# A change to a kernel

A Trainium2 kernel in Tile for eight cores. Each change is traced through the code before it is run; then its result is given, and at the end why.

## The inputs

From the reference program:

~~~python
kernel_name = 'mk_macaron_d1_jaxref_r8_b209a5'
~~~

The reference program's inputs, by name, type and shape, before any split over the cores:

~~~text
L0_attn_hidden_states: bfloat16 [4, 256, 256]
L0_attn_Wq: bfloat16 [256, 256]
L0_attn_Wk: bfloat16 [256, 256]
L0_attn_Wv: bfloat16 [256, 256]
L0_attn_Wo: bfloat16 [256, 256]
L0_attn_learnable_bias: bfloat16 [32, 128]
L0_attn_softmax_offset: bfloat16 [32]
L0_ffn_gate_w: bfloat16 [64, 256]
L0_ffn_w_gate: bfloat16 [64, 256, 176]
L0_ffn_w_up: bfloat16 [64, 256, 176]
L0_ffn_w_down: bfloat16 [64, 176, 256]
L0_ffn_sw_gate: bfloat16 [256, 352]
L0_ffn_sw_up: bfloat16 [256, 352]
L0_ffn_sw_down: bfloat16 [352, 256]
~~~

## The kernel

This version passes the check below. Parts that the changes do not touch are left out, as marked.

~~~python
import numpy as np
import ml_dtypes
import concourse.bass as bass
from concourse import mybir
BF = mybir.dt.bfloat16
F32 = mybir.dt.float32
FR = mybir.dt.float32r
AF = mybir.ActivationFunctionType
OP = mybir.AluOpType
AX = mybir.AxisListType
ET = mybir.EngineType
BIG = 2048.0
NEG = -30000.0
ALL = ("core_a", "core_b", "hbm")
def input_shard_spec():
    return {
        "L0_ffn_w_gate": (ALL, None, None),
        "L0_ffn_w_up": (ALL, None, None),
# ... lines 19 to 23 left out
def _constants():
# ... lines 25 to 27 left out
    ceo = np.broadcast_to((t[None, :] >= 64), (128, 128)).astype(np.float32)
    coe = np.broadcast_to((t[:, None] < 64), (128, 128)).astype(np.float32)
    iota = np.broadcast_to(np.repeat(np.arange(32), 8)[None, :], (128, 256)).astype(np.float32)
# ... lines 31 to 37 left out
    mask4 = (((t // 8) % 4)[:, None] == np.arange(4)[None, :]) * (8.0 ** -0.5)
# ... lines 39 to 42 left out
    cf = np.concatenate([np.eye(128), (t % 32)[:, None], mask4, maske.reshape(128, 16)], 1).astype(np.float32)
    tok = np.stack([_core_tokens(r) for r in range(8)])
    a2 = np.zeros((8, 128, 8, 256), np.float32)
    rope = np.zeros((8, 128, 512), np.float32)
    inv = 1.0 / 10000.0 ** (np.arange(4, dtype=np.float32) / 4)
    for r in range(8):
        cols = np.concatenate([tok[r], tok[r ^ 1]])
        for q in range(8):
            a2[r, :, q, :] = (tok[q][:, None] < cols[None, :]) - BIG * (tok[q][:, None] == cols[None, :])
# ... lines 52 to 58 left out
    return cb, sel, cf, a2.reshape(8, 128, 2048).astype(bf), rope, tt.astype(bf)
def kernel(tc, ins, outs):
    nc = tc.nc
    groups = [list(range(8))]
    x_d, out = ins["L0_attn_hidden_states"], outs[0]
    cb_n, sel_n, cf_n, a2_n, rope_n, tt_n = _constants()
    cb_d, sel_d, cf_d = nc.inline_tensor(cb_n, "c_cb"), nc.inline_tensor(sel_n, "c_sel"), nc.inline_tensor(cf_n, "c_cf")
    a2_d, rope_d, tt_d = nc.inline_tensor(a2_n, "c_a2"), nc.inline_tensor(rope_n, "c_rope"), nc.inline_tensor(tt_n, "c_tt")
    tbl = nc.dram_tensor("bias_tbl", [8, 512, 4], BF)
    with tc.sbuf_pool(name="w", bufs=1) as wp, tc.sbuf_pool(name="s", bufs=1) as sp, \
            tc.psum_pool(name="pa", bufs=4) as pa, tc.psum_pool(name="pb", bufs=2) as pb, \
            tc.manual_schedule(engines={ET.PE, ET.DVE, ET.Activation, ET.Pool}):
        def ps():
            return pa.tile([128, 512], F32, name="ps")
        def ps2():
            return pb.tile([128, 1024], F32, name="ps2")
        x_all = wp.tile([128, 8, 256], BF, name="x_all")
        xv = x_d.rearrange("b (q p) h -> p b q h", q=4)
        xt = x_all[:].rearrange("p (b two) h -> p b two h", two=2)
# ... lines 78 to 86 stand in the diff
        nc.vector.memset(wz[:], 0.0)
        def warm(n):
            t = ps2()
            for i in range(n):
                nc.tensor.matmul(t[:, 0:512], wz[:, 0:128], wz[:], start=True, stop=True)
        warm(8)
        pid_s = nc.sync.snap(nc.sync.partition_id())
        pid_v = nc.vector.snap(nc.vector.partition_id())
        half_s = nc.sync.snap(pid_s % 2)
        oth_v = nc.vector.snap((pid_v // 2) * 2 + ((pid_v % 2) * -1 + 1))
        ident, tri, ones, ceo, coe = (cb[:, 128 * i:128 * i + 128] for i in range(5))
        iota, comb = cb[:, 640:896], cb[:4, 896:898]
        identf, cvec, mask4, maske = cf[:, 0:128], cf[:, 128:129], cf[:, 129:133], cf[:, 133:149]
        nc.sync.dma_start(out=cf[:], in_=cf_d[:, :])
# ... lines 101 to 120 stand in the diff
        nc.sync.dma_start(out=swdb[:], in_=ins["L0_ffn_sw_down"].rearrange("(c p) i -> p c i", c=4))
        rope = wp.tile([128, 512], F32, name="rope")
        nc.sync.dma_start(out=rope[:], in_=rope_d[bass.ds(pid_s, 1), :, :].rearrange("a p c -> p (a c)"))
        offb = wp.tile([128, 32], BF, name="offb")
        nc.sync.dma_start(out=offb[:], in_=ins["L0_attn_softmax_offset"][None, :].broadcast_to([128, 32]))
        mhalf = wp.tile([128, 8], F32, name="mhalf")
        nc.gpsimd.memset(mhalf[:], -0.5)
        bigt = wp.tile([128, 1], F32, name="bigt")
# ... lines 129 to 131 left out
        for j in range(3):
            pf = wp.tile([128, 1024], F32, name="pf%d" % j)
            pl_ = wp.tile([128, 1024], BF, name="pl%d" % j)
            nc.gpsimd.memset(pf[:, 0:256], 0.0)
            nc.gpsimd.memset(pl_[:, 0:256], 0.0)
            pfs.append(pf)
            pls.append(pl_)
# ... lines 139 to 146 stand in the diff
        nc.vector.tensor_scalar(out=gmean[:], in0=gsum[:], scalar1=1.0 / 256, scalar2=None, op0=OP.mult)
        gc = sp.tile([64, 256], F32, name="gc")
        nc.vector.tensor_scalar(out=gc[:], in0=gw[:], scalar1=gmean[:], scalar2=None, op0=OP.subtract)
        gch = sp.tile([64, 256], BF, name="gch")
        nc.vector.tensor_copy(out=gch[:], in_=gc[:])
        gcl = sp.tile([64, 256], BF, name="gcl")
        nc.vector.tensor_tensor(out=gcl[:], in0=gc[:], in1=gch[:], op=OP.subtract)
# ... lines 154 to 178 stand in the diff
                        nc.tensor.transpose(pg[:, hc, j, :], src[:, hc::2], ident[:64, :64])
# ... lines 180 to 192 stand in the diff
            for j, r in enumerate(order[q]):
                n = 0
                for hc in range(2):
# ... lines 196 to 228 stand in the diff
            nc.vector.bn_stats(out=st[:], in_=src)
            nc.vector.bn_aggr(out=mv[:], in_=st[:])
            rs = sp.tile([128, 1], F32, name="rs" + tag)
            rstd_into(rs[:], mv[:, 1:2], 1)
            nc.vector.tensor_scalar(out=dst, in0=src, scalar1=mv[:, 0:1], scalar2=rs[:], op0=OP.subtract, op1=OP.mult)
        def dispatch(mask, tag, fill=None):
            mown = sp.tile([128, 8, 8], BF, name="mown" + tag)
            nc.vector.tensor_copy(out=mown[:], in_=mask[:, :, bass.ds(pid_v * 8, 8)])
            pc = ps()
            pcv = pc[:, 0:64].rearrange("p (r e) -> p r e", r=8)
            pc4 = pc[:, 0:64].rearrange("p (b two e) -> p b two e", two=2, e=8)
            m4 = mown[:].rearrange("p (b two) e -> p b two e", two=2)
            mm = [(pcv, tri, mown[:]),
                  (pc4[:, :, 0, :], ceo, m4[:, :, 1, :]),
                  (pc4[:, :, 1, :], coe, m4[:, :, 0, :])]
            for s in range(1, 4):
                for h in range(2):
                    mm.append((pc4[:, s:4, :, :], ones, m4[:, 0:4 - s, h:h + 1, :].broadcast_to([128, 4 - s, 2, 8])))
            for i, (o, l, r) in enumerate(mm):
                nc.tensor.matmul(o, l, r, start=(i == 0), stop=(i == len(mm) - 1), skip_group_check=True)
            if fill is not None:
                fill()
# ... lines 251 to 257 stand in the diff
                nc.vector.tensor_tensor(out=D[:], in0=pos[:, 2 * q:2 * q + 2, :].unsqueeze(2).broadcast_to([128, 2, 32, 8]),
                                        in1=io.broadcast_to([128, 2, 32, 8]), op=OP.is_equal)
                Ds.append(D)
            return Ds
        def onehot_pos(mask, nt, tag):
            pc = ps()
            n = 128 * nt
            for r in range(8):
                nc.tensor.matmul(pc[:64, 0:n], mask[:, r, :], a2[:, r, 0:n], start=(r == 0), stop=(r == 7))
            posT = sp.tile([64, 256], BF, name="posT" + tag, tag="posT")
            nc.scalar.activation(out=posT[:, 0:n], in_=pc[:64, 0:n], func=AF.Identity, bias=bigt[:64])
            OT = sp.tile([128, 16, n], BF, name="OT" + tag, tag="OT")
            return posT, OT
        def onehot_part(posT, OT, nt, j_, on_act):
            n = 128 * nt
            per = 512 // n
            k, q = j_ // (8 // per), (j_ % (8 // per)) * per
            po = ps()
            for j in range(per):
                s = 2 * (q + j) + k
                nc.tensor.matmul(po[:, j * n:j * n + n], sel[:, 128 * s:128 * s + 128], posT[:, 0:n], start=True, stop=True)
            src = po[:]
            if on_act:
                rp = sp.tile([128, 512], BF, name="rp", bufs=2)
                nc.scalar.copy(out=rp[:], in_=po[:])
                src = rp[:]
            nc.vector.tensor_scalar(out=OT[:, 8 * k + q:8 * k + q + per, :], in0=src.rearrange("p (a b) -> p a b", a=per), scalar1=cvec, scalar2=None, op0=OP.is_equal)
        cs = wp.tile([128, 2, 352], F32, name="cs")
        def colsums():
            for k in range(2):
                pcs = ps()
                for hc in range(2):
                    for e4 in range(4):
                        nc.tensor.matmul(pcs[32 * e4:32 * e4 + 32, 0:352], ones[:, 0:32], wgu[:, :, 4 * k + e4, hc, :],
                                         start=(hc == 0), stop=(hc == 1), tile_position=(0, 32 * e4))
                nc.scalar.copy(out=cs[:, k, :], in_=pcs[:, 0:352])
        def experts(Ds, xsrc, stat, tag, fills):
            first = stat is not None
            gx = [ps(), ps()]
# ... lines 297 to 299 left out
            fills[0]()
            bT = [sp.tile([128, 256], BF, name="bT%s%d" % (tag, hc)) for hc in range(2)]
            for hc in range(2):
                f = nc.scalar.copy if hc else nc.vector.tensor_copy
                f(out=bT[hc][:].rearrange("p (e c) -> p e c", e=8), in_=gx[hc][:, 0:256].rearrange("p (c e) -> p e c", e=8))
            sl = None
            pl = ps()
            if first:
                psr = ps()
                for r in range(8):
# ... lines 310 to 316 stand in the diff
                sl = sp.tile([128, 2, 2], F32, name="sl")
                nc.vector.tensor_copy(out=sl[:], in_=ps4)
                hr = sp.tile([128, 2, 2], F32, name="hr")
                nc.vector.tensor_scalar(out=hr[:, :, 0], in0=sl[:, :, 1], scalar1=0.5, scalar2=None, op0=OP.mult)
                nc.vector.tensor_tensor(out=hr[:, :, 1], in0=sl[:, :, 1], in1=sl[:, :, 1], op=OP.mult)
            pgb = ps2()
            pgu = [pgb[:, 0:352], pgb[:, 512:864]]
            for k in range(2):
                for hc in range(2):
                    for e4 in range(4):
# ... lines 327 to 333 stand in the diff
                n = 0
                for hc in range(2):
                    for v in vs:
                        nc.tensor.matmul(pl3[:, k, :], bT[hc][:, 128 * k:128 * k + 128], gwT[:, hc, v, :], start=(n == 0), stop=(n == 2 * len(vs) - 1), skip_group_check=True)
                        n += 1
            hdt = F32 if first else BF
# ... lines 340 to 343 left out
            for k in range(2):
                if first:
                    tgu = sp.tile([128, 352], F32, name="tgu%d" % k)
                    gu.append((tgu[:, 0:176], tgu[:, 176:352]))
                else:
                    gu.append((pgu[k][:, 0:176], pgu[k][:, 176:352]))
            def fix(k, j):
                if first:
                    nc.vector.scalar_tensor_tensor(out=gu[k][j], in0=cs[:, k, 176 * j:176 * j + 176], scalar=sl[:, k, 0:1], in1=pgu[k][:, 176 * j:176 * j + 176], op0=OP.mult, op1=OP.add)
            def hidden(k):
                nc.vector.scalar_tensor_tensor(out=th[k][:], in0=th[k][:], scalar=1.0, in1=gu[k][0], op0=OP.add, op1=OP.mult)
                nc.vector.tensor_tensor(out=hid[k][:], in0=th[k][:], in1=gu[k][1], op=OP.mult)
            def turn(k):
                ph = pa.tile([128, 2, 128], hdt, name="ps")
                for ic in range(2):
                    nc.tensor.transpose(ph[:88, ic, :], hid[k][:, 88 * ic:88 * ic + 88], identf if first else ident)
                hT = [sp.tile([88, 2, 128], BF, name="hTh%s%d" % (tag, k))]
                nc.scalar.copy(out=hT[0][:], in_=ph[:88])
                if first:
                    hT.append(sp.tile([88, 2, 128], BF, name="hTl%d" % k))
                    nc.vector.tensor_tensor(out=hT[1][:], in0=ph[:88], in1=hT[0][:], op=OP.subtract)
                hTs.append(hT)
            fix(0, 0)
            fix(1, 0)
# ... lines 368 to 373 stand in the diff
            turn(0)
            mx = sp.tile([128, 2], F32, name="mx" + tag)
            nc.vector.tensor_reduce(out=mx[:], in_=pl3, axis=AX.X, op=OP.max, negate=True)
            if first:
                nc.vector.tensor_tensor(out=mx[:], in0=mx[:], in1=sl[:, :, 1], op=OP.mult)
            fills[2]()
# ... lines 380 to 382 left out
            for k in range(2):
                nc.scalar.activation(out=ex[:, k, :], in_=pl3[:, k, :], func=AF.Exp, bias=mx[:, k:k + 1], scale=sl[:, k, 1:2] if first else 1.0, accum_out=sm[:, k:k + 1])
            fills[3]()
            pk = sp.tile([128, 2, 8], F32, name="pk" + tag)
            nc.vector.tensor_tensor(out=pk[:], in0=ex[:, :, bass.ds(pid_v * 8, 8)], in1=maske.rearrange("p (k e) -> p k e", k=2), op=OP.mult)
# ... lines 388 to 390 left out
            nc.vector.tensor_tensor(out=wsl[:], in0=wsl[:], in1=sm[:], op=OP.mult)
            if first:
                nc.vector.tensor_tensor(out=wsl[:], in0=wsl[:], in1=hr[:, :, 1], op=OP.mult)
            ys = []
            for k in range(2):
                py = ps()
                n = 0
                for b in hTs[k]:
                    for ic in range(2):
                        for e4 in range(4):
                            nc.tensor.matmul(py[32 * e4:32 * e4 + 32, 0:256], b[:, ic, 32 * e4:32 * e4 + 32], wd[:, ic, 4 * k + e4, :],
# ... lines 402 to 404 left out
                nc.scalar.activation(out=y[:, 0:256], in_=py[:, 0:256], func=AF.Copy, scale=wsl[:, k:k + 1])
                if first:
                    nc.vector.scalar_tensor_tensor(out=y[:, 256:512], in0=py[:, 0:256], scalar=wsl[:, k:k + 1], in1=y[:, 0:256], op0=OP.mult, op1=OP.subtract)
                ys.append(y)
            return ys
        def gather(srcs, width, tag):
            alls = [sp.tile([128, 8, width], BF, name="all%s%d" % (tag, i)) for i in range(len(srcs))]
            with tc.collective(replica_groups=groups, shared_outs=[a[:] for a in alls], sems=len(srcs)) as cc:
                incs = []
                for a, s_, sem in zip(alls, srcs, cc.sems):
                    incs.append(cc.remote_dma_broadcast_einops(a[:], s_, remote_sem=sem, repeat="R p f -> S p R f"))
# ... lines 416 to 418 left out
        def shared_part(hs, xTs, n, c, pool=False):
            pg_ = ps()
            for j in range(2):
                i = 0
                for xT_ in xTs:
                    for hc in range(2):
                        nc.tensor.matmul(pg_[:88, j * n:j * n + n], swb[:, j, hc, 88 * c:88 * c + 88], xT_[:, hc, :], start=(i == 0), stop=(i == 2 * len(xTs) - 1))
                        i += 1
            th = sp.tile([88, 256], F32, name="sth", bufs=2)
            if pool:
                up = sp.tile([88, 256], F32, name="sup", bufs=2)
                nc.scalar.copy(out=up[:, 0:n], in_=pg_[:88, n:2 * n])
            nc.scalar.activation(out=th[:, 0:n], in_=pg_[:88, 0:n], func=AF.Tanh, scale=0.5)
            nc.vector.scalar_tensor_tensor(out=th[:, 0:n], in0=th[:, 0:n], scalar=1.0, in1=pg_[:88, 0:n], op0=OP.add, op1=OP.mult)
            if pool:
                nc.gpsimd.tensor_tensor(out=hs[:, c, :], in0=th[:, 0:n], in1=up[:, 0:n], op=OP.mult)
            else:
# ... lines 436 to 500 stand in the diff
                cc.wait_inc(sem, inc, acquire=[a[:]])
        ya = ya_t
        nc.sync.dma_start(out=tbl[:, 256:384, :].rearrange("g d m -> d g m"), in_=lbT[:].rearrange("d (g m) -> d g m", m=4))
        bt0 = wp.tile([128, 8, 128, 4], BF, name="bt0")
        bt1 = wp.tile([128, 8, 64, 4], BF, name="bt1")
        h1 = half_s * 128
        for o, dst, delta in (
            (0, bt0[0:64, :, 0:64, :], 0), (1, bt0[64:128, :, 0:64, :], h1 - 64),
            (0, bt0[0:64, :, 64:128, :], h1 * -1 + 192), (1, bt0[64:128, :, 64:128, :], 128),
            (0, bt1[0:64], 0), (1, bt1[64:128], h1 * -1 + 64),
        ):
            src = bass.AP(tensor=tbl, offset=(delta + 193) * 4, ap=[[4, 64], [2048, 8], [1, 256]])
            nc.sync.dma_start(out=dst.rearrange("p g i m -> p g (i m)"), in_=src)
        pcA = [ps(), ps()]
# ... lines 515 to 522 stand in the diff
        mv1 = sp.tile([128, 2, 2], F32, name="mv1")
        rs1 = sp.tile([128, 2], F32, name="rs1")
        def x1_in(i):
            nc.vector.scalar_tensor_tensor(out=x1[:, i, :], in0=pcA[i][:, 0:256], scalar=0.25, in1=xo[:, i, :], op0=OP.mult, op1=OP.add)
            st = sp.tile([128, 6], F32, name="st1%d" % i)
            nc.vector.bn_stats(out=st[:], in_=x1[:, i, :])
            nc.vector.bn_aggr(out=mv1[:, i, :], in_=st[:])
            rstd_into(rs1[:, i:i + 1], mv1[:, i, 1:2], 1)
# ... lines 531 to 539 stand in the diff
                nc.vector.tensor_tensor(out=kv(x1l[:])[:, hc, :, i, ::-1], in0=src[:, hc], in1=kv(x1h[:])[:, hc, :, i, ::-1], op=OP.subtract)
        warm(3)
        x1_in(0)
        x1_in(1)
        x1_norm(0)
        warm(1)
# ... lines 546 to 552 stand in the diff
        qr = sp.tile([128, 2, 2, 64], F32, name="qr")
        qe = sp.tile([128, 2, 128, 4], FR, name="qe")
        ksb = sp.tile([128, 2, 256], F32, name="ksb")
        kT = sp.tile([128, 2, 256], FR, name="kT")
        def proj(dc):
            pq = ps()
            pq4 = pq[:, 0:256].rearrange("p (v b t) -> p v b t", v=2, b=2)
            for v, W in enumerate((wT[:, 0], wR[:, 0])):
                n = 0
                for xh in (x1h, x1l):
                    for hc in range(2):
                        nc.tensor.matmul(pq4[:, v], W[:, hc, 128 * dc:128 * dc + 128], kv(xh[:])[:, hc, :, 0, ::-1], start=(n == 0), stop=(n == 3))
                        n += 1
            pk_ = ps()
            pk3 = pk_[:].rearrange("p (v t) -> p v t", v=2)
            for v, W in enumerate((wT[:, 1], wR[:, 1])):
                n = 0
                for xh in (x1h, x1l):
                    for hc in range(2):
                        nc.tensor.matmul(pk3[:, v, :], W[:, hc, 128 * dc:128 * dc + 128], xh[:, hc, :], start=(n == 0), stop=(n == 3))
# ... lines 573 to 580 stand in the diff
        def bias(u):
            ss[u] = s = ps2()
            nc.tensor.matmul(s[:, 512:1024], ident, bt0[:, u].rearrange("p i m -> p (i m)"), start=True, stop=False)
            nc.tensor.matmul(s[:, 256:512], ident, bt1[:, u].rearrange("p i m -> p (i m)"), start=True, stop=False)
        def scores(u):
            s, dc, g = ss[u], u // 4, u % 4
            rows = slice(32 * g, 32 * g + 32)
            qf = qe[rows, dc].rearrange("p i m -> p (i m)")
            nc.tensor.matmul(s[:, 512:1024], kT[rows, dc, 0:128], qf, start=False, stop=True, tile_position=(32 * g, 0))
            nc.tensor.matmul(s[:, 256:512], kT[rows, dc, 128:256], qf[:, 256:512], start=False, stop=True, tile_position=(32 * g, 0))
            pf, pl_ = pfs[u % 3], pls[u % 3]
            nc.scalar.activation(out=pf[:, 256:1024], in_=s[:, 256:1024], func=AF.Exp)
        def split(u):
            pf, pl_ = pfs[u % 3], pls[u % 3]
            hi = pf[:].bitcast(BF).rearrange("p (c two) -> p c two", two=2)[:, :, 1]
            nc.vector.tensor_tensor(out=pl_[:, 256:1024], in0=pf[:, 256:1024], in1=hi[:, 256:1024], op=OP.subtract)
        def values(u):
            dc, g = u // 4, u % 4
            pf, pl_ = pfs[u % 3], pls[u % 3]
            hi = pf[:].bitcast(BF).rearrange("p (c two) -> p c two", two=2)[:, :, 1]
            hi4 = hi.rearrange("p (k i m) -> p k i m", k=2, m=4)
            lo4 = pl_[:].rearrange("p (k i m) -> p k i m", k=2, m=4)
            for m in range(4):
                h = u * 4 + m
                o = po3[dc][:, 4 * g + m, :]
# ... lines 606 to 609 left out
        bias(0)
        bias(1)
        pv = ps()
        pv3 = pv[:].rearrange("p (k d) -> p k d", k=2)
        for k in range(2):
            n = 0
            for xh in (x1h, x1l):
                for hc in range(2):
# ... lines 618 to 625 stand in the diff
        pos_ = [ps(), ps()]
        po3 = [p[:, 0:288].rearrange("p (h c) -> p h c", c=18) for p in pos_]
        for u in range(8):
# ... lines 629 to 634 stand in the diff
                split(u + 1)
            values(u)
        den = sp.tile([128, 32], F32, name="den")
        ao = sp.tile([128, 32, 8], F32, name="ao")
        pta = ps()
        pta3 = pta[:, 0:256].rearrange("p (c s) -> p c s", c=2)
        aoT = sp.tile([128, 2, 128], FR, name="aoT")
        pw2 = ps()
        for dc in range(2):
            hh = slice(16 * dc, 16 * dc + 16)
            nc.vector.tensor_tensor(out=den[:, hh], in0=po3[dc][:, :, 8], in1=eoff[:, hh], op=OP.add)
            nc.vector.reciprocal(out=den[:, hh], in_=den[:, hh])
            nc.scalar.copy(out=ao[:, hh, :], in_=po3[dc][:, :, 9:17])
            nc.vector.tensor_tensor(out=ao[:, hh, :], in0=po3[dc][:, :, 0:8], in1=ao[:, hh, :], op=OP.add)
            nc.vector.tensor_tensor(out=ao[:, hh, :], in0=ao[:, hh, :], in1=den[:, hh].unsqueeze(2).broadcast_to([128, 16, 8]), op=OP.mult)
            nc.tensor.transpose(pta3[:, dc, :], ao[:, hh, :].rearrange("p h d -> p (h d)"), identf)
            nc.scalar.copy(out=aoT[:, dc], in_=pta3[:, dc])
            nc.tensor.matmul(pw2[:, 0:256], aoT[:, dc, :], woT[:, dc, :], start=(dc == 0), stop=(dc == 1))
        x2 = sp.tile([128, 256], F32, name="x2")
        nc.vector.tensor_tensor(out=x2[:], in0=x1[:, 0, :], in1=pw2[:, 0:256], op=OP.add)
# ... lines 655 to 658 left out
        ptu = ps()
        ptu3 = ptu[:, 0:256].rearrange("p (c s) -> p c s", c=2)
        for hc in range(2):
            nc.tensor.transpose(ptu3[:, hc, :], xn2[:, hc::2], identf)
        x2T = sp.tile([128, 2, 128], F32, name="x2T")
        nc.scalar.copy(out=x2T[:], in_=ptu3)
        pl2 = ps()
        for hc in range(2):
# ... lines 667 to 671 left out
        nc.scalar.copy(out=x2Tb[:], in_=x2T[:])
        hs2 = sp.tile([88, 4, 128], BF, name="hs2")
        for c in range(4):
            shared_part(hs2, [x2Tb], 128, c)
        warm(10)
        (xa,) = gather([pk2[:]], 320, "x2")
        maskB = xa[:, :, 256:320]
        hold = {}
        Db = dispatch(maskB, "b", lambda: hold.update(o=onehot_pos(maskB, 1, "b")))
        posT2, OT2 = hold["o"]
        y2 = experts(Db, lambda r, hc: xa[:, r, hc:256:2], None, "b",
                     [lambda: None, lambda: onehot_part(posT2, OT2, 1, 0, True), lambda: onehot_part(posT2, OT2, 1, 1, True), lambda: onehot_part(posT2, OT2, 1, 2, False)])
        onehot_part(posT2, OT2, 1, 3, False)
        warm(6)
        yb = gather([t[:] for t in y2], 256, "yb")
        pcB = ps()
        combine([pcB[:, 0:256]], OT2, yb, hs2, swdb, 1, 1)
        x3 = sp.tile([128, 256], BF, name="x3")
        nc.vector.scalar_tensor_tensor(out=x3[:], in0=pcB[:, 0:256], scalar=0.25, in1=x2[:], op0=OP.mult, op1=OP.add)
        (oa,) = gather([x3[:]], 256, "o")
        ov = out.rearrange("b (q p) h -> p b q h", q=4)
        ot = oa[:].rearrange("p (b two) h -> p b two h", two=2)
# ... lines 694 to 697 left out
~~~

## The check

Each version is built for the chip and then run in the instruction-level simulator with its race detector on. The run must end, and the outputs must be finite and agree with the reference within bounds. A version can fail by a data race, a semaphore race, a deadlock, NaN or inf, wrong values, a read of memory that it has not written, or a refusal by the build. The simulator fills memory that was never written with NaN and refuses most reads of bytes that still belong to an earlier tile. Tile gives a tile its slot at its first write; tiles of one tag take their slots in the order in which the code first writes them, while other ready work may be reordered; a deadlock over slots is found when the kernel is built.

## Change 1, to the kernel above

~~~diff
--- before.py
+++ after.py
@@ -78,9 +78,9 @@
         gw = wp.tile([64, 256], BF, name="gw")
         cb = wp.tile([128, 898], BF, name="cb")
         cf = wp.tile([128, 149], F32, name="cf")
+        nc.scalar.dma_start(out=gw[:], in_=ins["L0_ffn_gate_w"][:, :])
         nc.sync.dma_start(out=xt[0:64, :, 0, :], in_=xv[:, :, 0, :])
         nc.scalar.dma_start(out=xt[64:128, :, 0, :], in_=xv[:, :, 3, :])
-        nc.sync.dma_start(out=gw[:], in_=ins["L0_ffn_gate_w"][:, :])
         nc.sync.dma_start(out=xt[0:64, :, 1, :], in_=xv[:, :, 1, :])
         nc.sync.dma_start(out=xt[64:128, :, 1, :], in_=xv[:, :, 2, :])
         wz = wp.tile([128, 512], BF, name="wz")
@@ -101,20 +101,20 @@
         lb = wp.tile([32, 128], BF, name="lb")
         nc.sync.dma_start(out=lb[:], in_=ins["L0_attn_learnable_bias"][:, :])
         nc.sync.dma_start(out=tbl[:, :, :], in_=tt_d[:, :, :])
+        swb = wp.tile([128, 2, 2, 352], BF, name="swb")
+        nc.sync.dma_start(out=swb[:, 0], in_=ins["L0_ffn_sw_gate"].rearrange("(p c) i -> p c i", c=2))
+        nc.sync.dma_start(out=swb[:, 1], in_=ins["L0_ffn_sw_up"].rearrange("(p c) i -> p c i", c=2))
+        wgu = wp.tile([128, 2, 8, 2, 176], BF, name="wgu")
+        for j, nm in enumerate(("L0_ffn_w_gate", "L0_ffn_w_up")):
+            nc.sync.dma_start(out=wgu[:, j].rearrange("p e c i -> p e (c i)"), in_=ins[nm].rearrange("e (p c) i -> p e (c i)", c=2))
+        a2 = wp.tile([128, 8, 256], BF, name="a2")
+        nc.sync.dma_start(out=a2[:], in_=a2_d[bass.ds(pid_s, 1), :, :].rearrange("a p (r c) -> p (a r) c", r=8))
         wqkvo = wp.tile([128, 4, 2, 256], BF, name="wqkvo")
         for i, nm in enumerate(("Wq", "Wk", "Wv", "Wo")):
             nc.sync.dma_start(out=wqkvo[:, i], in_=ins["L0_attn_" + nm].rearrange("(c p) i -> p c i", c=2))
-        wgu = wp.tile([128, 2, 8, 2, 176], BF, name="wgu")
-        for j, nm in enumerate(("L0_ffn_w_gate", "L0_ffn_w_up")):
-            nc.sync.dma_start(out=wgu[:, j].rearrange("p e c i -> p e (c i)"), in_=ins[nm].rearrange("e (p c) i -> p e (c i)", c=2))
         wd = wp.tile([88, 2, 8, 256], BF, name="wd")
         for ic in range(2):
             nc.sync.dma_start(out=wd[:, ic], in_=ins["L0_ffn_w_down"].rearrange("e (c p) h -> c p e h", c=2)[ic])
-        swb = wp.tile([128, 2, 2, 352], BF, name="swb")
-        nc.sync.dma_start(out=swb[:, 0], in_=ins["L0_ffn_sw_gate"].rearrange("(p c) i -> p c i", c=2))
-        nc.sync.dma_start(out=swb[:, 1], in_=ins["L0_ffn_sw_up"].rearrange("(p c) i -> p c i", c=2))
-        a2 = wp.tile([128, 8, 256], BF, name="a2")
-        nc.sync.dma_start(out=a2[:], in_=a2_d[bass.ds(pid_s, 1), :, :].rearrange("a p (r c) -> p (a r) c", r=8))
         sel = wp.tile([64, 2048], BF, name="sel")
         nc.sync.dma_start(out=sel[:], in_=sel_d[:, :])
         swdb = wp.tile([88, 4, 256], BF, name="swdb")
@@ -139,8 +139,7 @@
         va = wp.tile([128, 2, 32, 18], BF, name="va")
         nc.gpsimd.memset(va[:, :, :, 8:9], 1.0)
         def rstd_into(dst, var, n):
-            nc.gpsimd.tensor_scalar(out=dst, in0=var, scalar1=1e-5, scalar2=None, op0=OP.add)
-            nc.gpsimd.tensor_tensor(out=dst, in0=dst, in1=mhalf[:, 0:n], op=OP.pow)
+            nc.gpsimd.scalar_tensor_tensor(out=dst, in0=var, scalar=1e-5, in1=mhalf[:, 0:n], op0=OP.add, op1=OP.pow)
         gsum = sp.tile([64, 1], F32, name="gsum")
         nc.vector.reduce_sum(gsum[:], gw[:], axis=AX.X)
         gmean = sp.tile([64, 1], F32, name="gmean")
@@ -154,25 +153,41 @@
         maskA = sp.tile([128, 8, 64], BF, name="maskA")
         top8 = sp.tile([128, 8, 8], F32, name="top8")
         mvx = sp.tile([128, 8, 2], F32, name="mvx")
-        sx = sp.tile([128, 2, 2], F32, name="sx")
-        nmx = sp.tile([128, 2], F32, name="nmx")
+        sx = sp.tile([128, 4, 2], F32, name="sx")
+        nmx = sp.tile([128, 4], F32, name="nmx")
         sv = sp.tile([128, 8, 2], F32, name="sv")
         xT = sp.tile([128, 2, 4, 2, 128], BF, name="xT")
         sve = sv[:].rearrange("p (b two) v -> p two b v", two=2)
+        mve = mvx[:].rearrange("p (b two) v -> p two b v", two=2)
+        scr = sp.tile([128, 256], F32, name="scr", bufs=2)
+        xo = sp.tile([128, 2, 256], BF, name="xo")
+        so = sp.tile([128, 2, 3], F32, name="so")
+        sxo = sp.tile([128, 2, 2], F32, name="sxo")
+        xn = sp.tile([128, 2, 256], F32, name="xn")
+        xs = sp.tile([128, 2, 2, 256], BF, name="xs")
+        xnh = sp.tile([128, 2, 256], BF, name="xnh")
+        xnl = sp.tile([128, 2, 256], BF, name="xnl")
         def xstat(*rs):
             for r in rs:
                 st = sp.tile([128, 6], F32, name="stx", bufs=2)
                 nc.vector.bn_stats(out=st[:], in_=x_all[:, r, :])
                 nc.vector.bn_aggr(out=mvx[:, r, :], in_=st[:])
-        mve = mvx[:].rearrange("p (b two) v -> p two b v", two=2)
         def token_norm(q):
             nc.gpsimd.tensor_scalar(out=sve[:, q, :, 0], in0=mve[:, q, :, 0], scalar1=-1.0, scalar2=None, op0=OP.mult)
             rstd_into(sve[:, q, :, 1], mve[:, q, :, 1], 4)
         order = [[0, 2, 4, 6], [1, 3, 5, 7]]
-        xstat(0, 2, 4, 6)
-        token_norm(0)
+        pts = []
         for q in range(2):
-            if q == 1:
+            pt = pa.tile([128, 4, 2, 128], BF, name="ps")
+            pts.append(pt)
+            for j, r in enumerate(order[q]):
+                for hc in range(2):
+                    nc.tensor.transpose(pt[:, j, hc, :], x_all[:, r, hc::2], ident)
+            if q == 0:
+                nc.scalar.copy(out=xT[:, 0, 0:2], in_=pt[:, 0:2])
+                nc.vector.tensor_copy(out=xT[:, 0, 2:4], in_=pt[:, 2:4])
+                for i, who in enumerate((pid_v, oth_v)):
+                    nc.vector.tensor_copy(out=xo[:, i:i + 1, :], in_=x_all[:, bass.ds(who, 1), :])
                 pg = pa.tile([128, 2, 3, 64], BF, name="ps")
                 for hc in range(2):
                     for j, src in enumerate((gch, gcl, gw)):
@@ -180,13 +195,18 @@
                 gwT = wp.tile([128, 2, 3, 64], BF, name="gwT")
                 nc.vector.tensor_copy(out=gwT[:], in_=pg[:])
                 gwTf = wp.tile([128, 2, 64], F32, name="gwTf")
-            pt = pa.tile([128, 4, 2, 128], BF, name="ps")
-            for j, r in enumerate(order[q]):
-                for hc in range(2):
-                    nc.tensor.transpose(pt[:, j, hc, :], x_all[:, r, hc::2], ident)
-            nc.scalar.copy(out=xT[:, q, 0:2], in_=pt[:, 0:2])
-            nc.vector.tensor_copy(out=xT[:, q, 2:4], in_=pt[:, 2:4])
-        xstat(1)
+            else:
+                nc.scalar.copy(out=xT[:, 1, 0:2], in_=pt[:, 0:2])
+                nc.vector.tensor_copy(out=xT[:, 1, 2:4], in_=pt[:, 2:4])
+        for i in range(2):
+            nc.scalar.activation(out=scr[:], in_=xo[:, i, :], func=AF.Copy, accum_out=sxo[:, i, 0:1])
+        nc.gpsimd.tensor_scalar(out=so[:, :, 0], in0=sxo[:, :, 0], scalar1=-1.0 / 256, scalar2=None, op0=OP.mult)
+        for i in range(2):
+            nc.scalar.activation(out=scr[:], in_=xo[:, i, :], func=AF.Square, bias=so[:, i, 0:1], accum_out=sxo[:, i, 1:2])
+        nc.gpsimd.tensor_scalar(out=sxo[:, :, 1], in0=sxo[:, :, 1], scalar1=1.0 / 256, scalar2=None, op0=OP.mult)
+        rstd_into(so[:, :, 1], sxo[:, :, 1], 2)
+        nc.gpsimd.tensor_tensor(out=so[:, :, 2], in0=so[:, :, 0], in1=so[:, :, 1], op=OP.mult)
+        xstat(0, 2)
         plogs = [ps(), ps()]
         plog3 = [p[:, 0:256].rearrange("p (r e) -> p r e", r=4) for p in plogs]
         for q in range(2):
@@ -196,33 +216,31 @@
                     for v in range(2):
                         nc.tensor.matmul(plog3[q][:, j, :], xT[:, q, j, hc, :], gwT[:, hc, v, :], start=(n == 0), stop=(n == 3))
                         n += 1
-        plb = pa.tile([128, 32], BF, name="ps")
-        nc.tensor.transpose(plb[:], lb[:], ident[:32, :32])
-        lbT = sp.tile([128, 32], BF, name="lbT")
-        nc.scalar.copy(out=lbT[:], in_=plb[:])
-        scr = sp.tile([128, 256], F32, name="scr", bufs=2)
-        for b in range(2):
-            nc.scalar.activation(out=scr[:], in_=x_all[:, 2 * b + 5, :], func=AF.Copy, accum_out=sx[:, b, 0:1])
+        warm(2)
+        for b in range(4):
+            nc.scalar.activation(out=scr[:], in_=x_all[:, 2 * b + 1, :], func=AF.Copy, accum_out=sx[:, b, 0:1])
+        for i in range(2):
+            nc.gpsimd.tensor_scalar(out=xn[:, i, :], in0=xo[:, i, :], scalar1=so[:, i, 0:1], scalar2=so[:, i, 1:2], op0=OP.add, op1=OP.mult)
+            nc.scalar.activation(out=xs[:, 0, i, :], in_=xo[:, i, :], func=AF.Identity, bias=so[:, i, 2:3], scale=so[:, i, 1:2])
         nc.gpsimd.tensor_scalar(out=nmx[:], in0=sx[:, :, 0], scalar1=-1.0 / 256, scalar2=None, op0=OP.mult)
-        for b in range(2):
-            nc.scalar.activation(out=scr[:], in_=x_all[:, 2 * b + 5, :], func=AF.Square, bias=nmx[:, b:b + 1], accum_out=sx[:, b, 1:2])
-        nc.gpsimd.tensor_scalar(out=mve[:, 1, 2:4, :], in0=sx[:], scalar1=1.0 / 256, scalar2=None, op0=OP.mult)
-        wT = wp.tile([128, 3, 2, 256], BF, name="wT")
-        woT = wp.tile([128, 2, 256], FR, name="woT")
-        wR = wp.tile([128, 2, 2, 256], BF, name="wR")
-        for i in range(4):
-            pw = pa.tile([128, 2, 2, 128], BF, name="ps")
-            for ic in range(2):
-                for oc in range(2):
-                    nc.tensor.transpose(pw[:, ic, oc, :], wqkvo[:, i, oc, 128 * ic:128 * ic + 128], ident)
-            pwv = pw[:].rearrange("p a b c -> p a (b c)")
-            nc.scalar.copy(out=wT[:, i] if i < 3 else woT[:], in_=pwv)
-        warm(4)
+        for i in range(2):
+            nc.gpsimd.tensor_tensor(out=xs[:, 1, i, :], in0=xn[:, i, :], in1=xs[:, 0, i, :], op=OP.subtract)
+        for b in range(4):
+            nc.scalar.activation(out=scr[:], in_=x_all[:, 2 * b + 1, :], func=AF.Square, bias=nmx[:, b:b + 1], accum_out=sx[:, b, 1:2])
+        nc.gpsimd.tensor_scalar(out=mve[:, 1], in0=sx[:], scalar1=1.0 / 256, scalar2=None, op0=OP.mult)
+        token_norm(1)
         for q in range(2):
             for j, r in enumerate(order[q]):
                 nc.vector.max(out=top8[:, r, :], in_=plog3[q][:, j, :])
             v2 = lambda t: t.rearrange("p (b two) e -> p b two e", two=2)[:, :, q, :]
             nc.vector.tensor_tensor(out=v2(maskA[:]), in0=plog3[q], in1=v2(top8[:])[:, :, 5:6].broadcast_to([128, 4, 64]), op=OP.is_ge)
+        def own_turn():
+            for v, dst in enumerate((xnh, xnl)):
+                pxn = pa.tile([128, 2, 256], BF, name="ps")
+                for i in range(2):
+                    for hc in range(2):
+                        nc.tensor.transpose(pxn[:, hc, 128 * i:128 * i + 128], xs[:, v, i, hc::2], ident)
+                nc.scalar.copy(out=dst[:], in_=pxn[:])
         def layernorm(dst, src, tag):
             st = sp.tile([128, 6], F32, name="st" + tag)
             mv = sp.tile([128, 2], F32, name="mv" + tag)
@@ -251,7 +269,6 @@
             pos = sp.tile([128, 8, 8], BF, name="pos" + tag)
             nc.vector.tensor_scalar(out=pos[:], in0=pcv, scalar1=BIG, scalar2=None, op0=OP.add)
             Ds = []
-            warm(2)
             io = iota.rearrange("p (c e) -> p c e", e=8).unsqueeze(1)
             for q in range(4):
                 D = sp.tile([128, 2, 32, 8], BF, name="D%s%d" % (tag, q), tag="D%d" % q)
@@ -310,7 +327,6 @@
                     nc.tensor.matmul(psr[:4, 0:256], stat[:, r, :], Ds[r // 2][:, r % 2].rearrange("p c e -> p (c e)"), start=(r == 0), stop=(r == 7))
                 slr = sp.tile([4, 256], BF, name="slr")
                 nc.scalar.copy(out=slr[:].rearrange("p (e c) -> p e c", e=8), in_=psr[:4, 0:256].rearrange("p (c e) -> p e c", e=8))
-                colsums()
                 ps4 = pl[:, 128:132].rearrange("p (k v) -> p k v", k=2)
                 for k in range(2):
                     nc.tensor.matmul(ps4[:, k, :], slr[:, 128 * k:128 * k + 128], comb, start=True, stop=True)
@@ -327,7 +343,6 @@
                         e = 4 * k + e4
                         nc.tensor.matmul(pgu[k][32 * e4:32 * e4 + 32, :], bT[hc][:, 32 * e:32 * e + 32], wgu[:, :, e, hc, :],
                                          start=(hc == 0), stop=(hc == 1), tile_position=(0, 32 * e4))
-            fills[1]()
             pl3 = pl[:, 0:128].rearrange("p (k e) -> p k e", k=2)
             vs = (0, 1) if first else (2,)
             for k in range(2):
@@ -368,6 +383,7 @@
             for k in range(2):
                 nc.scalar.activation(out=th[k][:], in_=gu[k][0], func=AF.Tanh, scale=hr[:, k, 0:1] if first else 0.5)
             fix(0, 1)
+            fills[1]()
             hidden(0)
             fix(1, 1)
             hidden(1)
@@ -436,65 +452,63 @@
                 nc.vector.tensor_tensor(out=hs[:, c, :], in0=th[:, 0:n], in1=pg_[:88, n:2 * n], op=OP.mult)
         def combine(pcs, OTt, chunks, hsT, swd_, nt, nh):
             nk = len(chunks)
-            for i in range(nt):
-                for c in range(4):
-                    nc.tensor.matmul(pcs[i], hsT[:, c, 128 * i:128 * i + 128], swd_[:, c, :], start=(c == 0), stop=False)
             for k in range(nk):
                 for i in range(nt):
                     for r in range(8):
                         for v in range(nh):
                             nc.tensor.matmul(pcs[i], OTt[:, 8 * k + r, 128 * i:128 * i + 128], chunks[k][:, r, 256 * v:256 * v + 256],
-                                             start=False, stop=(k == nk - 1 and r == 7 and v == nh - 1))
-        rot = []
+                                             start=(k == 0 and r == 0 and v == 0), stop=(k == nk - 1 and r == 7 and v == nh - 1))
+                if k == 0:
+                    for i in range(nt):
+                        for c in range(4):
+                            nc.tensor.matmul(pcs[i], hsT[:, c, 128 * i:128 * i + 128], swd_[:, c, :], start=False, stop=False)
         ya_t = [sp.tile([128, 8, 512], BF, name="ya%d" % k) for k in range(2)]
-        Da = dispatch(maskA[:], "a", lambda: xstat(3))
-        token_norm(1)
+        hs = sp.tile([88, 4, 256], FR, name="hsa", tag="hs")
+        wT = wp.tile([128, 3, 2, 256], BF, name="wT")
+        woT = wp.tile([128, 2, 256], FR, name="woT")
+        wR = wp.tile([128, 2, 2, 256], BF, name="wR")
+        hold = {}
+        def weight_turn(i):
+            pw = pa.tile([128, 2, 2, 128], BF, name="ps")
+            for ic in range(2):
+                for oc in range(2):
+                    nc.tensor.transpose(pw[:, ic, oc, :], wqkvo[:, i, oc, 128 * ic:128 * ic + 128], ident)
+            nc.scalar.copy(out=wT[:, i] if i < 3 else woT[:], in_=pw[:].rearrange("p a b c -> p a (b c)"))
+        def weight_rot(i):
+            pr = wT[:, i].rearrange("p a (h two d) -> p a h two d", two=2, d=4)
+            wr = wR[:, i].rearrange("p a (h two d) -> p a h two d", two=2, d=4)
+            nc.gpsimd.tensor_scalar(out=wr[:, :, :, 0, :], in0=pr[:, :, :, 1, :], scalar1=-1.0, scalar2=None, op0=OP.mult)
+            nc.gpsimd.tensor_copy(out=wr[:, :, :, 1, :], in_=pr[:, :, :, 0, :])
+        plb = pa.tile([128, 32], BF, name="ps")
+        nc.tensor.transpose(plb[:], lb[:], ident[:32, :32])
+        lbT = sp.tile([128, 32], BF, name="lbT")
+        nc.scalar.copy(out=lbT[:], in_=plb[:])
+        Da = dispatch(maskA[:], "a", lambda: (colsums(), own_turn()))
+        xstat(4, 6)
+        token_norm(0)
         stat = sp.tile([128, 8, 4], BF, name="stat")
         nc.gpsimd.tensor_copy(out=stat[:, :, 0:2], in_=sv[:])
         nc.gpsimd.tensor_tensor(out=stat[:, :, 2:4], in0=sv[:], in1=stat[:, :, 0:2], op=OP.subtract)
         nc.gpsimd.tensor_copy(out=gwTf[:], in_=gwT[:, :, 2, :])
-        for i in range(2):
-            pr = wT[:, i].rearrange("p a (h two d) -> p a h two d", two=2, d=4)
-            wr = wR[:, i].rearrange("p a (h two d) -> p a h two d", two=2, d=4)
-            rot.append((wr, pr))
-        xo = sp.tile([128, 2, 256], BF, name="xo")
-        so = sp.tile([128, 2, 2], F32, name="so")
-        xn = sp.tile([128, 2, 256], F32, name="xn")
-        xnh = sp.tile([128, 2, 256], BF, name="xnh")
-        xnl = sp.tile([128, 2, 256], BF, name="xnl")
-        hs = sp.tile([88, 4, 256], FR, name="hsa", tag="hs")
-        def own_tokens():
-            for i, who in enumerate((pid_v, oth_v)):
-                nc.vector.tensor_copy(out=xo[:, i:i + 1, :], in_=x_all[:, bass.ds(who, 1), :])
-                nc.vector.tensor_copy(out=so[:, i:i + 1, :], in_=sv[:, bass.ds(who, 1), :])
-        xs = sp.tile([128, 2, 2, 256], BF, name="xs")
-        def own_norm():
-            for i in range(2):
-                nc.gpsimd.tensor_scalar(out=xn[:, i, :], in0=xo[:, i, :], scalar1=so[:, i, 0:1], scalar2=so[:, i, 1:2], op0=OP.add, op1=OP.mult)
-                nc.gpsimd.tensor_copy(out=xs[:, 0, i, :], in_=xn[:, i, :])
-                nc.gpsimd.tensor_tensor(out=xs[:, 1, i, :], in0=xn[:, i, :], in1=xs[:, 0, i, :], op=OP.subtract)
-        def own_turn():
-            for v, dst in enumerate((xnh, xnl)):
-                pxn = pa.tile([128, 2, 256], BF, name="ps")
-                for i in range(2):
-                    for hc in range(2):
-                        nc.tensor.transpose(pxn[:, hc, 128 * i:128 * i + 128], xs[:, v, i, hc::2], ident)
-                nc.scalar.copy(out=dst[:], in_=pxn[:])
         sa = [xnh, xnl]
         y = experts(Da, lambda r, hc: x_all[:, r, hc::2], stat[:], "a",
-                    [lambda: (own_tokens(), own_norm()), own_turn, lambda: shared_part(hs, sa, 256, 0, True), lambda: shared_part(hs, sa, 256, 1, True)])
+                    [lambda: None, lambda: (shared_part(hs, sa, 256, 0, True), hold.update(o=onehot_pos(maskA[:], 2, "a"))),
+                     lambda: shared_part(hs, sa, 256, 1, True), lambda: None])
         with tc.collective(replica_groups=groups, shared_outs=[a[:] for a in ya_t], sems=2) as cc:
             yi = [cc.remote_dma_broadcast_einops(a[:], s_[:], remote_sem=sem, repeat="R p f -> S p R f") for a, s_, sem in zip(ya_t, y, cc.sems)]
+            posT, OT = hold["o"]
+            swdr = wp.tile([88, 4, 256], FR, name="swdr")
+            for j_ in range(4):
+                onehot_part(posT, OT, 2, j_, True)
             for c in (2, 3):
                 shared_part(hs, sa, 256, c, True)
-            posT, OT = onehot_pos(maskA[:], 2, "a")
-            swdr = wp.tile([88, 4, 256], FR, name="swdr")
+            for j_ in range(4, 8):
+                onehot_part(posT, OT, 2, j_, True)
             nc.gpsimd.tensor_copy(out=swdr[:], in_=swdb[:])
-            for wr, pr in rot:
-                nc.gpsimd.tensor_scalar(out=wr[:, :, :, 0, :], in0=pr[:, :, :, 1, :], scalar1=-1.0, scalar2=None, op0=OP.mult)
-                nc.gpsimd.tensor_copy(out=wr[:, :, :, 1, :], in_=pr[:, :, :, 0, :])
-            for j_ in range(8):
-                onehot_part(posT, OT, 2, j_, True)
+            for i in range(4):
+                weight_turn(i)
+            for i in range(2):
+                weight_rot(i)
             eoff = wp.tile([128, 32], F32, name="eoff")
             nc.scalar.activation(out=eoff[:], in_=offb[:], func=AF.Exp)
             for a, sem, inc in zip(ya_t, cc.sems, yi):
@@ -515,8 +529,8 @@
         combine([p[:, 0:256] for p in pcA], OT, ya, hs, swdr, 2, 2)
         x1 = sp.tile([128, 2, 256], F32, name="x1")
         xn1 = sp.tile([128, 2, 256], F32, name="xn1")
-        pt = ps()
-        pt3 = pt[:].rearrange("p (c s) -> p c s", c=2)
+        x1p = [ps(), ps()]
+        pt3 = [p[:, 0:256].rearrange("p (c s) -> p c s", c=2) for p in x1p]
         x1h = sp.tile([128, 2, 256], BF, name="x1h")
         x1l = sp.tile([128, 2, 256], BF, name="x1l")
         kv = lambda t: t.rearrange("p c (b o t) -> p c b o t", b=2, o=2)
@@ -531,9 +545,9 @@
         def x1_norm(i):
             nc.vector.tensor_scalar(out=xn1[:, i, :], in0=x1[:, i, :], scalar1=mv1[:, i, 0:1], scalar2=rs1[:, i:i + 1], op0=OP.subtract, op1=OP.mult)
             for hc in range(2):
-                nc.tensor.transpose(pt3[:, hc, 128 * i:128 * i + 128], xn1[:, i, 128 * hc:128 * hc + 128], identf)
+                nc.tensor.transpose(pt3[i][:, hc, :], xn1[:, i, 128 * hc:128 * hc + 128], identf)
         def x1_split(i):
-            src = pt3[:, :, 128 * i:128 * i + 128].rearrange("p c (b t) -> p c b t", b=2)
+            src = pt3[i].rearrange("p c (b t) -> p c b t", b=2)
             for hc in range(2):
                 nc.scalar.copy(out=kv(x1h[:])[:, hc, :, i, ::-1], in_=src[:, hc])
             for hc in range(2):
@@ -546,7 +560,7 @@
         x1_norm(1)
         x1_split(0)
         x1_split(1)
-        warm(4)
+        warm(2)
         cs_k = rope[:].rearrange("p (v t) -> p v t", v=2)
         cs_q = rope[:].rearrange("p (v b o t) -> p v b o t", v=2, b=2, o=2)[:, :, :, 0, ::-1]
         qsb = sp.tile([128, 2, 2, 2, 64], F32, name="qsb", bufs=1)
@@ -573,8 +587,8 @@
                         n += 1
             nc.vector.tensor_tensor(out=qsb[:, dc], in0=pq4, in1=cs_q, op=OP.mult)
             nc.vector.tensor_tensor(out=qr[:, dc], in0=qsb[:, dc, 0], in1=qsb[:, dc, 1], op=OP.add)
-            nc.vector.tensor_tensor(out=qe[:, dc], in0=qr[:, dc].rearrange("p b t -> p (b t)").unsqueeze(2).broadcast_to([128, 128, 4]),
-                                    in1=mask4.unsqueeze(1).broadcast_to([128, 128, 4]), op=OP.mult)
+            for m in range(4):
+                nc.scalar.activation(out=qe[:, dc, :, m], in_=qr[:, dc].rearrange("p b t -> p (b t)"), func=AF.Copy, scale=mask4[:, m:m + 1])
             nc.vector.tensor_tensor(out=ksb[:], in0=pk3, in1=cs_k, op=OP.mult)
             nc.vector.tensor_tensor(out=kT[:, dc, :], in0=ksb[:, 0, :], in1=ksb[:, 1, :], op=OP.add)
         ss = {}
@@ -618,8 +632,8 @@
                     nc.tensor.matmul(pv3[:, k, :], xh[:, hc, 128 * k:128 * k + 128], wT[:, 2, hc, :], start=(n == 0), stop=(n == 3))
                     n += 1
         pv4 = pv3.rearrange("p k (h d) -> p k h d", d=8)
+        scores(0)
         nc.scalar.copy(out=va[:, :, :, 0:8], in_=pv4)
-        scores(0)
         nc.vector.tensor_tensor(out=va[:, :, :, 9:17], in0=pv4, in1=va[:, :, :, 0:8], op=OP.subtract)
         scores(1)
         split(0)
@@ -629,6 +643,8 @@
             if u + 2 < 8:
                 bias(u + 2)
                 scores(u + 2)
+            if u < 6:
+                warm(1)
             if u == 0:
                 proj(1)
             if u + 1 < 8:
~~~

### Trace

1. Hunks in diff order.
 - The `gw` load moves to the ACT queue.
 - The `swb`, `wgu`, `a2` and `wqkvo` loads are reordered.
 - `rstd_into` becomes one Pool instruction.
 - Statistics: `sx` and `nmx` grow to 4 columns. New `so` (3 columns) and `sxo`; `xo`, `xn`, `xs`, `xnh`, `xnl` are created earlier. The code of `pt` and `pg` (tag "ps") is rearranged; with `plogs` they keep their order.
 - Odd cores' statistics go to ACT. Own-token normalisation moves before the mask, and `own_turn` becomes a dispatch fill.
 - `warm(2)` leaves `dispatch`, `colsums()` leaves `experts`, and `fills[1]()` moves after `fix(0, 1)`.
 - `combine` issues the hidden-state matmuls after chunk 0.
 - `weight_turn` moves into the collective, where the work of `weight_rot` already stood; `onehot_pos` moves into a fill.
 - `x1p` becomes two "ps" tiles. `qe` is written by ACT. `scores(0)` precedes the `va` copy. `warm(1)` enters the attention loop.

2. Loads. Each moved `dma_start` keeps its tile and source, and each tile is created on the line before its load. `gw` is written on the ACT queue before `reduce_sum` reads it, a dependence Tile tracks. Nothing here depends on queue order.

3. `rstd_into`: `scalar_tensor_tensor(out=dst, in0=var, scalar=1e-5, in1=mhalf[:, 0:n], op0=OP.add, op1=OP.pow)` gives (var + 1e-5)^-0.5, as the two old instructions did. Shapes: token norm is [128,4] against `mhalf[:, 0:4]`, own tokens [128,2] against `mhalf[:, 0:2]`, `x1_in` [128,1]. All operands are SBUF, so the Pool ban on PSUM is respected. Does Pool accept this form? The old lines ran `add` and `pow` there, but no other printed line issues `scalar_tensor_tensor` on Pool, and the Trainium skill does not say. This stays a residual risk.

4. Own tokens. `xo` is copied by DVE from `x_all` at `pid_v` and `oth_v`. ACT sums it into `sxo[:, i, 0]`, and Pool writes `so0 = -sum/256`. ACT's Square with bias `so0` sums the squared deviation into `sxo[:, i, 1]`; Pool scales by 1/256, writes `so1 = rstd`, then `so2 = so0*so1`. Then `xn = (xo+so0)*so1`, while ACT writes `xs0 = so1*xo + so2`, the same quantity rounded to bf16. The residual `xs1 = xn - xs0` carries whatever that rounding left, so the split still sums to `xn`. Every column of `so` is written before its first read.

5. ACT against Pool, both in written order. ACT: sums, squares (wait `so0`), four odd sums, two `xs0` (wait `so2`), four squares (wait `nmx`). Pool: `so0`, the scaling, `so1`, `so2`, two `xn`, `nmx` (waits the odd sums), two `xs1` (wait `xs0`), scale into `mve[:, 1]`. Could these form a cycle? ACT's `xs0` needs Pool work that precedes `nmx`; Pool's `nmx` needs ACT work that precedes `xs0`; ACT's last squares need only `nmx`. Each wait points to earlier work, so there is no cycle.

6. Is all of `mvx` written? Odd r = 2b+1 for b = 0..3 is covered by `mve[:, 1]`, [128,4,2] from `sx`. Even r: `xstat(0, 2)`, then `xstat(4, 6)`, then `token_norm(0)`. `stat` reads `sv` after both norms. First trip b=0 is r=1, last b=3 is r=7; no hole.

7. "ps" slots (4) through the start: `pt0`, `pg`, `pt1`, `plog0` fill them. `plog1` takes the slot of `pt0`, whose readers are the two `xT` copies, neither of which needs a later PE instruction. `plb` then takes the slot of `pg` or `pt1`. `pc` of dispatch follows. Its matmuls need `mown`, which DVE writes after the mask's reads of `plogs`, so both of those slots clear.

8. The fill: `colsums` uses two "ps" tiles and `own_turn` two more, while `pc` stays live until `pos`. Their readers are ACT copies that wait only on PE. Even one at a time in three slots they drain. `xs` comes from step 5, before any of this. `cs` is written once, before `fix` reads it; dispatch "b" passes another fill, so it is not rewritten.

9. `experts` "a": `gx0`, `gx1`, `psr`, `pl` make exactly four. At `fills[1]` only `pl` of these is needed; `shared_part` takes one, `onehot_pos` one, `turn(0)` one, and `fills[2]` reuses the first. DVE waits in `shared_part` on ACT's tanh, which follows the two expert tanhs; those need `hr`, `fix(0,0)` and `fix(1,0)`, all issued earlier on DVE. The order closes. In "b", `onehot_part` waits on an ACT copy behind tanhs that read `pgu` straight from PE; also closed.

10. `hold` exists before the `experts` call, and `hold.update` runs at trace time, before `posT, OT = hold["o"]`. `OT` and `posT` of "b" share a tag with "a", but their first writes come after `combine` for "a" in code order.

11. `combine`: per output i, the first matmul is k=0, r=0, v=0 with `start=True`; the four hidden-state matmuls have `start=False`; the last is k=1, r=7, v=nh-1 with stop. `pcA[0]` and `pcA[1]` are separate banks, so one start does not clear the other's bits; the Trainium skill's PSUM page puts that clearing at a bank by quadrant. All four `hs` slices (c=0,1 in fills, 2,3 in the collective) and `swdr` are written earlier. The sum has the same terms.

12. Weight preparation: four `pw` tiles pass through "ps", each read by one ACT copy; `weight_rot(0)` and `(1)` read `wT[:, 0]` and `wT[:, 1]` after those copies. `proj` reads `wT` and `wR` much later. `lbT` is written before the DMA into `tbl`.

13. `x1p`: `pcA0`, `pcA1`, `x1p0`, `x1p1` are four slots. `x1_in` on DVE frees `pcA` without needing `x1p`, so `pq` and `pk_` of `proj(0)` get slots. `pt3[i]` is [128,2,128], and transpose and split index it alike.

14. `qe`: for m = 0..3, `qe[:, dc, :, m]` is `qr` flattened times `mask4[:, m:m + 1]`, the same product as the broadcast form. Scale is a [128,1] fp32 operand, which ACTIVATE takes. All four columns are written before `scores` reads them.

15. "ps2" slots (2) in the loop. Before it, `ss[0]` holds A and `ss[1]` holds B. u=0: `bias(2)` takes A after exp(0); `warm(1)` takes B after exp(1). u=1: `bias(3)` takes B after the warm matmul; warm takes A after exp(2), issued already in `scores(2)`. A middle trip, u=3, repeats this with exp(4). u=5: `bias(7)`, `scores(7)`, then warm behind exp(6). u=6 and 7 add none. No warm tile waits on an exponential issued later, and `proj(1)` uses "ps", not "ps2".

16. `scores(0)` before the `va` copy: exp(0) needs `bias(0)`, `qe` and `kT`; the copy needs only `pv`. DVE's residual into `va[:, :, :, 9:17]` still follows the copy by data. At `proj(1)` at most `pv`, `pos_` and its own two tiles matter, and `pv`'s readers are issued earlier.

17. SBUF growth is `sxo`, wider `sx`, `nmx` and `so`: tens of bytes per partition. `xo`, `xn`, `xs`, `wT` and others only move.

18. Weighing: no fault was found. The riskiest new access is `warm(1)` in the two-slot "ps2" ring, closed by exp of the previous trip's `scores` being issued first. The remaining doubt is the Pool form in step 3, a build refusal if anything. The forecast is a pass.

Verdict before the run: it passes the check (chance of passing: 80 in 100).

### Result

The version was refused by the build.

~~~text
ValueError: I-244: Engine Pool is invalid for TensorScalarPtr instruction. Must be DVE. A scalar_tensor_tensor runs only on the Vector engine (DVE), and the compiler refuses the program. Use nc.vector.scalar_tensor_tensor
~~~

## Trying a fix

Step 3 left this open as a residual risk. The message's `TensorScalarPtr` on `Engine Pool` is the new `nc.gpsimd.scalar_tensor_tensor` in `rstd_into`, the only printed one on Pool. Restoring its two Pool instructions supplies legal forms and keeps the work off DVE's written order, unlike the `nc.vector` form.

~~~diff
--- before.py
+++ after.py
@@ -140,5 +140,6 @@
         nc.gpsimd.memset(va[:, :, :, 8:9], 1.0)
         def rstd_into(dst, var, n):
-            nc.gpsimd.scalar_tensor_tensor(out=dst, in0=var, scalar=1e-5, in1=mhalf[:, 0:n], op0=OP.add, op1=OP.pow)
+            nc.gpsimd.tensor_scalar(out=dst, in0=var, scalar1=1e-5, scalar2=None, op0=OP.add)
+            nc.gpsimd.tensor_tensor(out=dst, in0=dst, in1=mhalf[:, 0:n], op=OP.pow)
         gsum = sp.tile([64, 1], F32, name="gsum")
         nc.vector.reduce_sum(gsum[:], gw[:], axis=AX.X)
~~~

Both restored Pool forms passed in the version before the change, and the second reads `dst` at the same partitions and columns the first wrote. No tile or cross-engine wait is added, so the order of step 5 stands. The refusal came before any run, so a deadlock over "ps" slots, a race or a wrong value elsewhere in this large change could still be hidden. The printed orders close, so a pass is likelier. Chance of passing: 84 in 100.

The patched version passed the check.

The run confirms that `rstd_into` with two Pool instructions is accepted by the build and that the rest of change 1 passes the check; the patched version was not run on a chip. The patch cures the fault by removing the refused instruction. It gives up only the fusion into one instruction, and no other printed line needs the same repair. The other hunks passed together, and no run tested one of them alone.

## Why change 1 failed

The deciding rule comes from the build: the fused scalar-and-tensor form is bound to the Vector engine, whatever its operands hold and whichever two operations it combines. Before the change, `rstd_into` kept to that rule by issuing the sum as a `tensor_scalar` and the power as a `tensor_tensor`, two forms that Pool accepts.

No program exists, so only the build objects.

The trace in hindsight. Step 3 reached the deciding line and asked the right question: "Does Pool accept this form?" It then left it as "a residual risk", and the last step counted that as a doubt under a forecast of a pass. The step had already noted that no other printed line issues the form on Pool. The printed contrast was stronger than that: every other `scalar_tensor_tensor` is on `nc.vector`, including the one in `shared_part`, where under `pool=True` only the plain `tensor_tensor` goes to `nc.gpsimd`. That evidence pointed towards a refusal without proving it.

Step 3 also took the legality of `add` and `pow` in separate Pool instructions as support for the fused one, which is a different instruction. Two small slips had no bearing on the result: step 1 calls `so` new, though the kernel before the change had it with two columns, and step 2 says that each tile is created on the line before its load, though `cb` and `cf` are created between `gw` and its `dma_start`, and a `for` line stands between `wgu` or `wqkvo` and its loads. Each tile is still created before its load.

To carry over. When a change fuses two Pool instructions into a `scalar_tensor_tensor`, check that the fused instruction itself is allowed on that engine: the build accepts it only on the Vector engine, even where both of its ALU operations run on Pool separately.
